# A change to a kernel

A Trainium2 kernel in raw Bass. Each change is traced through the code before it is run; then its result is given, and at the end why.

## The inputs

From the reference program:

~~~python
kernel_name = 'mk_perceiver_d2_seqx_r4_79e72f'
~~~

The reference program's inputs, by name, type and shape:

~~~text
x: float32 [1, 128, 512]
ctx_2048: float32 [1, 12544, 512]
mask_BxSx4224_bf0: bool [1, 128, 1056]
L0_xattn_W_fc: float32 [512, 512]
L0_xattn_b_fc: float32 [512]
L0_xattn_W_q: float32 [512, 512]
L0_xattn_b_q: float32 [512]
L0_xattn_W_k: float32 [512, 512]
L0_xattn_b_k: float32 [512]
L0_xattn_W_v: float32 [512, 512, 1, 1]
L0_xattn_b_v: float32 [512]
L0_attn_log_decay: float32 [16]
L0_attn_Wq: float32 [512, 512]
L0_attn_Wk: float32 [512, 512]
L0_attn_Wv: float32 [512, 512]
L0_attn_Wo: float32 [512, 512]
L0_attn_Wg1: float32 [512, 32]
L0_attn_Wg2: float32 [32, 512]
L0_attn_norm_w: float32 [512]
L0_ffn_gate_w: float32 [16, 512]
L0_ffn_w_gate: float32 [16, 512, 352]
L0_ffn_w_up: float32 [16, 512, 352]
L0_ffn_w_down: float32 [16, 352, 512]
L0_ffn_sw_gate: float32 [512, 704]
L0_ffn_sw_up: float32 [512, 704]
L0_ffn_sw_down: float32 [704, 512]
L1_xattn_wq: float32 [512, 512]
L1_xattn_wk: float32 [512, 512]
L1_xattn_wv: float32 [512, 512]
L1_xattn_wo: float32 [512, 512]
L1_attn_W_in: float32 [1024, 512]
L1_attn_W_out: float32 [512, 1024]
L1_attn_A_theta: float32 [2, 512, 16]
L1_attn_B_real: float32 [2, 512, 16]
L1_attn_B_imag: float32 [2, 512, 16]
L1_attn_C_real: float32 [2, 512, 16]
L1_attn_C_imag: float32 [2, 512, 16]
L1_attn_norm_w: float32 [512]
L1_ffn_w_up: float32 [1024, 512]
L1_ffn_w_down: float32 [512, 1024]
~~~

## The kernel

This version passes the check below. Parts that the changes do not touch are left out, as marked.

~~~python
from contextlib import ExitStack
import concourse.bass as bass
from concourse import mybir
ALU = mybir.AluOpType
ACT = mybir.ActivationFunctionType
AX = mybir.AxisListType
F32 = mybir.dt.float32
F32R = mybir.dt.float32r
BF16 = mybir.dt.bfloat16
P = 128
D = 512
KC = D // P
H = 16
DH = D // H
HG = 4
NG = H // HG
CT = 512
EPS = 1e-5
E = 16
TOPK = 4
I = 352
NE = E + 2
# ... lines 23 to 25 left out
I2 = 1024
MAGIC = 12582912.0
I32 = mybir.dt.int32
# ... lines 29 to 31 left out
def perceiver_kernel(nc, x_in, ctx_in, ctxT_in, WfcT_in, WqT_in, WkT_in, WvT_in, bcol_in, rows_in,
# ... lines 33 to 35 left out
    NTOK = ctx_in.shape[0]
    FULL = NTOK // CT
    TAIL = NTOK - FULL * CT
    NCH = FULL + 1
    assert TAIL % P == 0 and 0 < TAIL < CT and FULL % 2 == 0
    ctx = ExitStack()
    with ctx:
        def sb(name, shape, dt=F32):
            return ctx.enter_context(nc.sbuf_tensor(name, shape, dt))
        sems = {}
        def S(name):
            if name not in sems:
                sems[name] = ctx.enter_context(nc.semaphore(name))
            return sems[name]
        SC = [ctx.enter_context(nc.psum_tensor(f"scores{j}", [P, 512], F32)) for j in range(4)]
        TB = ctx.enter_context(nc.psum_tensor("turned", [P, 512], F32))
        PVB = ctx.enter_context(nc.psum_tensor("weighted", [P, 512], F32))
        GB = [ctx.enter_context(nc.psum_tensor(f"gemm{j}", [P, 512], F32)) for j in range(2)]
        BANKS = [*SC, TB, PVB, *GB]
        Wfc = [sb(f"wfc_{p}", [P, KC, D], F32R) for p in ("hi", "lo")]
        Wk = [sb(f"wk_{p}", [P, KC, D], F32R) for p in ("hi", "lo")]
        Wv = [sb(f"wv_{p}", [P, KC, D], F32R) for p in ("hi", "lo")]
        cx = [sb(f"ctx_{p}", [P, KC, CT], F32R) for p in ("hi", "lo")]
        sup = [sb(f"sup_{p}", [P, KC, CT], F32R) for p in ("hi", "lo")]
        kk = [sb(f"k_{p}", [P, NG, CT], F32R) for p in ("hi", "lo")]
# ... lines 61 to 64 left out
        def ar(at, *dims):
            n = 1
            for d in dims:
                n *= d
            assert at + n <= AR
            v = arena[:, at:at + n]
            if len(dims) == 2:
                v = v.rearrange("p (a b) -> p a b", a=dims[0])
            if len(dims) == 3:
                v = v.rearrange("p (a b c) -> p a b c", a=dims[0], b=dims[1])
            return v
# ... lines 76 to 83 left out
        ra = ar(12800, D)
        rb = ar(12288, D)
        w32 = {"k": ar(4096, KC, D), "v": ar(6144, KC, D), "fc": ar(8192, KC, D), "q": ar(10240, KC, D)}
        A_w = {"q": ar(0, KC, D), "k": ar(2048, KC, D), "v": ar(6144, KC, D), "o": ar(8704, KC, D)}
        A_g2 = arena[0:DH, 8192:8704]
        A_q, A_k, A_v, A_s = ar(10752, NG, P), ar(11264, NG, P), ar(11776, D), ar(12288, D)
        A_row = ar(12800, D)
        EW = 2 * KC * I + 3 * D
        e_gate = [ar(EW * i, KC, I) for i in range(3)]
        e_up = [ar(EW * i + KC * I, KC, I) for i in range(3)]
# ... lines 94 to 106 stand in the diff
        S_row, S_t = ar(14336, D), ar(13824, D)
# ... lines 108 to 114 stand in the diff
        xT = sb("xT", [P, KC, P])
        bcol = sb("bcol", [P, 3, KC])
        ldb = sb("log_decay", [P, H])
# ... lines 118 to 122 left out
        nb = [sb(f"nbias{i}", [P, H]) for i in range(2)]
# ... lines 124 to 129 left out
        diff = sb("distance", [P, P])
        low = sb("lower", [P, 16, 16])
        wt = sb("route", [P, NE])
        pr = sb("route_probs", [P, E])
        c1 = sb("cols", [P, H])
# ... lines 135 to 152 left out
        def ge(eng, sem, value):
            if isinstance(value, int) and value <= 0:
                return
            eng.wait_ge(sem, value)
# ... lines 157 to 169 left out
        def _(sp):
            def load(dst, src, name):
                sp.dma_start(dst, src).then_inc(S(name), 16)
            def load_w(dst, src, name):
                load(dst, src.rearrange("(c p) n -> p c n", p=P), name)
# ... lines 175 to 187 stand in the diff
            for r, part in enumerate((kk[0], kk[1], kk[0])):
# ... lines 189 to 225 left out
            sp.wait_ge(S("ctx_lo_ready"), NCH)
            load_w(A_w["q"], A_Wq, "a_wq")
            sp.wait_ge(S("sup_lo_ready"), KC * NCH)
            load_w(A_w["k"], A_Wk, "a_wk")
            sp.wait_ge(S("pv_done"), NG * FULL)
# ... lines 231 to 239 stand in the diff
                sp.dma_start(e_gate[i], one(eg_in).rearrange("(c p) n -> p c n", p=P)).then_inc(name, 16)
# ... lines 241 to 244 left out
            sp.wait_ge(S("a_projected"), 2)
# ... lines 246 to 252 stand in the diff
                    sp.wait_ge(S("down_done"), i * 3 + k + 1)
# ... lines 254 to 316 stand in the diff
                    .then_inc(S("ctx_lo_ready"), 1)
            def body(s, n_proj, n_att, n_prev, odd=None, n_next=CT):
                c = s + 1
                if n_proj:
                    for f in range(KC):
                        pool.wait_ge(S("sup_hi_ready"), KC * c + f + 1)
# ... lines 323 to 330 stand in the diff
            pool.wait_ge(S("decays_ready"), H)
            dv = decayT.rearrange("p j g c -> p (j g) c")
            pool.affine_select(out=dv, in_=dv, compare_op=ALU.is_ge, fill=0.0, base=0,
                               pattern=[[0, H], [1, P]], channel_multiplier=-1).then_inc(S("decays_masked"), 1)
# ... lines 335 to 337 left out
                body(i * 2 + 2, CT, CT, CT, 0)
# ... lines 339 to 367 stand in the diff
                        .then_inc(S("decays_ready"), 1)
            def evacuate(c, u, n):
                act.wait_ge(S("gemm_done"), NU * c + u + 1)
                bank = GB[u % 2]
                if u < 4:
                    ge(act, S("sup_lo_ready"), KC * (c - 1) + u + 1)
                    act.activation(sup32[:, u, 0:n], bank[:, 0:n], ACT.Relu,
                                   bias=bcol[:, 0, u:u + 1]).then_inc(S("unit_evacuated"), 1)
                elif u < 8:
# ... lines 377 to 381 left out
                    act.activation(kk[0][:, g, 0:n], bank[:, 0:n], ACT.Identity,
                                   bias=bcol[:, 2, g:g + 1]).then_inc(S("unit_evacuated"), 1)
                else:
                    t = u - 8
# ... lines 386 to 392 stand in the diff
                par = s % 2 if isinstance(s, int) else odd
                parity["c"] = 1 - par
                c = s + 1
                for g in range(NG):
                    first = isinstance(c, int) and c == 0
# ... lines 398 to 455 left out
            expert_turned(15, 0)
# ... lines 457 to 475 stand in the diff
        @block.tensor
        def _(pe):
# ... lines 478 to 481 left out
            pe.wait_ge(S("ident_ready"), 1)
# ... lines 483 to 500 left out
            def projection(c, u, n, order=None):
# ... lines 502 to 506 left out
                if u < 4:
# ... lines 508 to 512 left out
                    mms = [(bank[:, 0:n], Wfc[a][:, d, cols], cx[b][:, d, 0:n])
                           for d in range(KC) for a, b in ((0, 0), (0, 1), (1, 0))]
                elif u < 8:
                    cols = slice((u - 4) * P, (u - 3) * P)
# ... lines 517 to 530 stand in the diff
# ... lines 531 to 617 left out
            def product(bank, lhs, rhs, n=D):
                for c in range(KC):
                    last = pe.matmul(bank[:, 0:n], lhs[:, c, :], rhs[:, c, :], start=(c == 0), stop=(c == KC - 1))
                return last
            def product_T(bank, w, x):
                for m in range(KC):
                    for c in range(KC):
                        last = pe.matmul(bank[:, m * P:(m + 1) * P], w[:, c, m * P:(m + 1) * P], x[:, c, :],
                                         start=(c == 0), stop=(c == KC - 1))
                return last
# ... lines 628 to 631 left out
            product_T(SC[0], A_w["q"], xT[:]).then_inc(S("a_projected"), 1)
            pe.wait_ge(S("a_wk"), 16)
            product_T(SC[1], A_w["k"], xT[:]).then_inc(S("a_projected"), 1)
            pe.wait_ge(S("a_wv"), 16)
            product(SC[2], xT[:], A_w["v"]).then_inc(S("a_projected"), 1)
            pe.wait_ge(S("small_weights"), 32)
            for c in range(KC):
                last = pe.matmul(SC[3][0:DH, 0:P], A_g1[:, c, :], xT[:, c, :], start=(c == 0), stop=(c == KC - 1))
            last.then_inc(S("a_g1_done"), 1)
# ... lines 641 to 647 stand in the diff
                    rows = slice(DH * j, DH * j + DH)
                    last = pe.matmul(AB[j][:, g * P:(g + 1) * P], A_k[rows, g, :], A_q[rows, g, :],
# ... lines 650 to 656 stand in the diff
            last.then_inc(S("a_o_done"), 1)
# ... lines 658 to 664 stand in the diff
            pe.wait_ge(S("xT_ready"), 3)
            product(SC[3], xT[:], E_g[:], E).then_inc(S("logits_done"), 1)
            UB = [SC[3], PVB, GB[0]]
            def gate_up(e, k, n):
# ... lines 669 to 673 left out
                product(UB[k], xT[:], e_up[k], I).then_inc(S("gate_up_done"), 1)
# ... lines 675 to 703 left out
# ... lines 704 to 756 stand in the diff
            pe.wait_ge(S("c_wo"), 16)
            product(SC[2], xT[:], C_w["o"]).then_inc(S("c_out_done"), 1)
# ... lines 759 to 768 left out
            pe.wait_ge(S("s_wout"), 16)
# ... lines 770 to 772 left out
            def total(n):
# ... lines 774 to 798 stand in the diff
            last.then_inc(S("ffn_done"), 1)
        @block.vector
        def _(dve):
# ... lines 802 to 816 left out
            def layernorm(dst, src, name):
                link(dve.bn_stats(stat[:], src))
                link(dve.bn_aggr(mv[:], stat[:]))
# ... lines 820 to 827 stand in the diff
                    dve.wait_ge(S("dbg"), 16 * i)
            dve.memset(nb1[1][:], 1e30)
# ... lines 830 to 833 left out
# ... lines 834 to 845 stand in the diff
            dve.tensor_copy(xT[:], TB[:].rearrange("p (c n) -> p c n", c=KC)).then_inc(S("refT_ready"), 1)
            def ctx_hi(c, n):
                dve.wait_ge(S("ctx_loaded"), 16 * (c + 1))
                ge(dve, S("gemm_done"), NU * (c - 1) + 4)
# ... lines 850 to 856 stand in the diff
                dve.wait_ge(S("q_hi_ready"), NG)
                for m in range(NG):
                    dve.scalar_tensor_tensor(out=kk[1][:, m, 0:P], in0=SC[1][:, m * P:(m + 1) * P],
                                             scalar=bcol[:, 1, m:m + 1], in1=kk[0][:, m, 0:P],
                                             op0=ALU.add, op1=ALU.subtract).then_inc(S("q_lo_ready"), 1)
            def unit(c, u, n):
                if u < 4:
                    dve.wait_ge(S("unit_evacuated"), NU * c + u + 1)
                    dve.tensor_copy(sup[0][:, u, 0:n], sup32[:, u, 0:n]).then_inc(S("sup_hi_ready"), 1)
                elif u < 8:
                    g = u - 4
                    dve.wait_ge(S("unit_evacuated"), NU * c + u + 1)
                    dve.scalar_tensor_tensor(out=kk[1][:, g, 0:n], in0=GB[u % 2][:, 0:n],
                                             scalar=bcol[:, 2, g:g + 1], in1=kk[0][:, g, 0:n],
                                             op0=ALU.add, op1=ALU.subtract).then_inc(S("k_lo_ready"), 1)
# ... lines 872 to 937 left out
            def norm_and_turn(i, bank):
                layernorm(xn[:], xa[:], "xn_ready")
                dve.wait_ge(S("xn_turned"), i + 1)
                dve.tensor_copy(xT[:], bank[:].rearrange("p (c n) -> p c n", c=KC)).then_inc(S("xT_ready"), 1)
            def flat(v):
                return v.rearrange("p a b -> p (a b)")
            norm_and_turn(1, TB)
            def silu(dst, bank, n):
                dve.wait_ge(S("a_tanh"), n)
# ... lines 947 to 954 stand in the diff
                dj = flat(decayT[:, j, :, :])
# ... lines 956 to 961 left out
            link(dve.reduce_sum(c1[:], A_s.rearrange("p (h i) -> p h i", h=H), AX.X))
            link(dve.tensor_scalar(c1[:], c1[:], 1.0 / DH, EPS, ALU.mult, ALU.add))
# ... lines 964 to 976 stand in the diff
            link(dve.reduce_max(c1[:, 0:1], SC[3][:, 0:E], AX.X))
            dve.tensor_scalar(c1[:, 0:1], c1[:, 0:1], -1.0, None, ALU.mult).then_inc(S("route_nmax_ready"), 1)
# ... lines 979 to 997 left out
            def hidden(e, k):
                dve.wait_ge(S("mid_tanh"), e + 1)
                dve.tensor_scalar(mid[k], mid[k], 0.5, 0.5, ALU.mult, ALU.add).then_inc(S("mid_sigmoid"), 1)
# ... lines 1001 to 1009 left out
            dve.wait_ge(S("down_done"), NE)
# ... lines 1011 to 1024 stand in the diff
                dve.wait_ge(S("c_max_done"), c + 1)
                dve.scalar_tensor_tensor(out=nb1[odd][:], in0=q1[:], scalar=-SCALE1, in1=nb1[1 - odd][:],
                                         op0=ALU.mult, op1=ALU.min).then_inc(S("c_nbias_low"), 1)
# ... lines 1028 to 1036 stand in the diff
                dve.wait_ge(S("c_pv_done"), c + 1)
# ... lines 1038 to 1064 stand in the diff
            dve.wait_ge(S("s_xi_done"), 1)
# ... lines 1066 to 1070 left out
            link(dve.tensor_tensor(xa[:], xa[:], xn[:], ALU.add))
# ... lines 1072 to 1078 stand in the diff
            snapshot(5)
# ... lines 1080 to 1094 left out
            def quantize(n, name):
                y = had[1][:, 0:n]
                link(dve.tensor_reduce(q1[:], y, AX.X, ALU.max, apply_absolute_value=True))
                link(dve.tensor_scalar(q1[:], q1[:], 1e-5, None, ALU.max))
                link(dve.reciprocal(c1[:, 0:1], q1[:]))
                link(dve.tensor_scalar(c1[:, 0:1], c1[:, 0:1], 127.0, None, ALU.mult))
                link(dve.tensor_scalar(y, y, c1[:, 0:1], MAGIC, ALU.mult, ALU.add))
                link(dve.tensor_scalar(y, y, -MAGIC, 127.0, ALU.add, ALU.min))
                dve.tensor_scalar(y, y, -127.0, None, ALU.max).then_inc(S(name), 1)
            def ternary(w, parts, i, name):
                w2 = flat(w)
                link(dve.reciprocal(wri[:, i:i + 1], wsc[:, i:i + 1]))
                link(dve.tensor_scalar(w2, w2, wri[:, i:i + 1], MAGIC, ALU.mult, ALU.add))
                link(dve.tensor_scalar(w2, w2, -MAGIC, 1.0, ALU.add, ALU.min))
                for p, (dst, src) in enumerate(parts):
                    last = dve.tensor_scalar(dst, src, -1.0, None, ALU.max)
                last.then_inc(S(name), 1)
            def mean_abs(w, i, name):
# ... lines 1113 to 1116 left out
                link(dve.tensor_scalar(wsc[:, i:i + 1], SC[3][:, i:i + 1], 1.0 / (D * I2), 1e-5, ALU.mult, ALU.max))
# ... lines 1118 to 1129 stand in the diff
            for half in range(2):
                last = dve.tensor_scalar(had[1][:, half * D:(half + 1) * D], GB[half][:], c2[:, 0:1], 0.0,
                                         ALU.mult, ALU.max)
# ... lines 1133 to 1150 stand in the diff
    g = lambda name: np.ascontiguousarray(np.asarray(a[name]))
# ... lines 1152 to 1154 left out
    Wv = np.asarray(a["L0_xattn_W_v"]).reshape(D, D)
# ... lines 1156 to 1177 left out
def kernel(**inputs):
# ... lines 1179 to 1183 left out
    for name, a in _layout(inputs):
        arrays[f"in_{name}"] = a
        args.append(nc.dram_tensor(f"in_{name}", a.shape, _mybir.dt.from_np(a.dtype), kind="ExternalInput").ap())
# ... lines 1187 to 1190 left out
~~~

## The check

Each version is built for the chip and then run in the instruction-level simulator with its race detector on. The run must end, and the outputs must be finite and agree with the reference within bounds. A version can fail by a data race, a semaphore race, a deadlock, NaN or inf, wrong values, a read of memory that it has not written, or a refusal by the build. The simulator fills memory that was never written with NaN and refuses most reads of bytes that still belong to an earlier tile.

## Change 1, to the kernel above

~~~diff
--- before.py
+++ after.py
@@ -94,13 +94,14 @@
         e_down = [ar(EW * i + 2 * KC * I, 3, D) for i in range(3)]
         mid = [ar(3 * EW + I * i, I) for i in range(3)]
         midT = [ar(3 * EW + 3 * I + 3 * P * i, 3, P) for i in range(3)]
-        C_w = {"q": ar(0, KC, D), "k": ar(2048, KC, D), "v": ar(4352, KC, D), "o": ar(6400, KC, D)}
-        C_ctx = [ar(0, KC, D), ar(2048, KC, D)]
-        C_ctxT = [ar(8704, KC, CT), ar(10752, KC, CT)]
-        C_v, C_k = ar(4352, D), ar(4864, KC, P)
+        C_w = {"q": ar(0, KC, D), "k": ar(8704, KC, D), "v": ar(10752, KC, D), "o": ar(8704, KC, D)}
+        C_ctx = [ar(6400, KC, D), ar(0, KC, D)]
+        C_ctxT = [ar(2048, KC, CT), ar(4352, KC, CT)]
         C_p = [ar(12800, CT), ar(13312, CT)]
-        C_pT = [ar(13824, CT), ar(14336, CT)]
-        C_q = ar(14848, KC, P)
+        C_v, C_q, C_k = ar(13824, D), ar(14336, KC, P), ar(14848, KC, P)
+        C_Tparts, C_parts = [cx, Wfc], [sup, Wk]
+        C_pparts = [[kk[x][:, i, :] for x in range(2)] for i in range(2)]
+        C_qparts = [Wv[x][:, :, 0:P] for x in range(2)]
         S_b, S_c = ar(5376, 2, NC8, DS), ar(5632, 2, NC8, DS)
         S_in, S_out = ar(8704, KC, I2), ar(0, NC8, D)
         S_y = ar(12800, NC8, P)
@@ -108,7 +109,6 @@
         U32, D32 = ar(4096, KC, I2), ar(8704, NC8, D)
         had = [ar(12800, I2), ar(13824, I2)]
         ident = sb("ident", [P, P])
-        identb = sb("identb", [P, P], BF16)
         ones = sb("ones", [P, P])
         xa = sb("xa", [P, D])
         xn = sb("xn", [P, D])
@@ -175,13 +175,13 @@
             load(xa[:], x_in, "x_loaded")
             load_w(w32["fc"], WfcT_in, "wfc_loaded")
             load_w(ctx32, ctxT_in[:, 0:CT], "ctx_loaded")
-            load(ra, rows_in[0, :].partition_broadcast(P), "bfc_row_loaded")
-            load(bcol[:], bcol_in, "bcol_loaded")
+            load(ra, rows_in[0, :].partition_broadcast(P), "biases_loaded")
+            load(bcol[:], bcol_in, "biases_loaded")
             load_w(w32["q"], WqT_in, "wq_loaded")
             load_w(w32["k"], WkT_in, "wk_loaded")
             load_w(w32["v"], WvT_in, "wv_loaded")
-            load(rb, rows_in[1, :].partition_broadcast(P), "bv_row_loaded")
-            load(ldb[:], ld_in.partition_broadcast(P), "ld_loaded")
+            load(rb, rows_in[1, :].partition_broadcast(P), "bv_decay_loaded")
+            load(ldb[:], ld_in.partition_broadcast(P), "bv_decay_loaded")
             sp.wait_ge(S("q_hi_ready"), NG)
             sp.wait_ge(S("q_lo_ready"), NG)
             qs = qstack[:].rearrange("p (g j) n -> p g j n", j=HG)
@@ -231,9 +231,9 @@
             load_w(A_w["v"], A_Wv, "a_wv")
             sp.wait_ge(S("weighted_read"), NCH)
             load(A_g2, A_Wg2, "a_g2")
-            load_w(A_w["o"], A_Wo, "a_wo")
+            load_w(A_w["o"], A_Wo, "a_out_weights")
             sp.wait_ge(S("rescaled"), NCH)
-            load(A_row, rows_in[2, :].partition_broadcast(P), "a_row")
+            load(A_row, rows_in[2, :].partition_broadcast(P), "a_out_weights")
             def load_expert(e, i):
                 one = (lambda w: w[e]) if isinstance(e, int) else (lambda w: w[bass.ds(e, 1)].squeeze(0))
                 name = S(f"expert_loaded{i}")
@@ -246,7 +246,7 @@
             load_expert(0, 0)
             sp.wait_ge(S("a_gate_done"), 1)
             load_expert(1, 1)
-            sp.wait_ge(S("x2_ready"), 1)
+            sp.wait_ge(S("x_ready"), 1)
             load_expert(2, 2)
             with sp.Fori(0, NE // 3 - 1) as i:
                 for k in range(3):
@@ -254,63 +254,67 @@
                     load_expert(i * 3 + (k + 3), k)
             sp.wait_ge(S("down_done"), NE - 2)
             load_w(C_w["q"], C_wqT, "c_wq")
+            load_w(C_ctxT[0], ctxT_in[:, 0:CT], "c_ctxT_loaded0")
+            sp.wait_ge(S("down_done"), NE - 1)
+            load_w(C_ctxT[1], ctxT_in[:, CT:2 * CT], "c_ctxT_loaded1")
+            load_w(C_ctx[0], ctx_in[0:CT, :], "c_ctx_loaded0")
+            sp.wait_ge(S("down_done"), NE)
             load_w(C_w["k"], C_wkT, "c_wk")
-            sp.wait_ge(S("down_done"), NE - 1)
             load_w(C_w["v"], C_wvT, "c_wv")
-            load_w(C_w["o"], C_woT, "c_wo")
-            sp.wait_ge(S("down_done"), NE)
+            sp.wait_ge(S("c_projected"), 1)
+            load_w(C_ctx[1], ctx_in[CT:2 * CT, :], "c_ctx_loaded1")
             def load_ctx(c, n, odd):
                 at = c * CT
                 sl = slice(at, at + n) if isinstance(at, int) else bass.ds(at, n)
-                ge(sp, S("c_scores_done"), c - 1)
+                sp.wait_ge(S("c_ctxT_lo"), c - 1)
                 sp.dma_start(C_ctxT[odd][:, :, 0:n], ctxT_in[:, sl].rearrange("(c p) n -> p c n", p=P))\
                     .then_inc(S(f"c_ctxT_loaded{odd}"), 16)
-                ge(sp, S("c_pv_done"), c - 1)
-                if isinstance(c, int) and c == 0:
-                    sp.wait_ge(S("c_qkv_done"), 1)
+                sp.wait_ge(S("c_ctx_lo"), c - 1)
                 sp.dma_start(C_ctx[odd][:, 0:n // P, :], ctx_in[sl, :].rearrange("(t p) d -> p t d", p=P))\
                     .then_inc(S(f"c_ctx_loaded{odd}"), 16)
-            load_ctx(0, CT, 0)
-            load_ctx(1, CT, 1)
-            load(S_b, S_B, "s_bc")
-            load(S_c, S_C, "s_bc")
-            with sp.Fori(0, (FULL - 2) // 2) as i:
-                load_ctx(i * 2 + 2, CT, 0)
-                load_ctx(i * 2 + 3, CT, 1)
+            load_ctx(2, CT, 0)
+            load_ctx(3, CT, 1)
+            sp.wait_ge(S("c_projected"), 2)
+            load_w(C_w["o"], C_woT, "c_wo")
+            with sp.Fori(0, (FULL - 4) // 2) as i:
+                load_ctx(i * 2 + 4, CT, 0)
+                load_ctx(i * 2 + 5, CT, 1)
             load_ctx(FULL, TAIL, 0)
+            sp.wait_ge(S("c_ctxT_lo"), NCH)
+            sp.wait_ge(S("c_ctx_lo"), NCH)
             sp.wait_ge(S("c_scores_done"), NCH)
+            load_w(S_out, S_WoutT, "s_wout")
+            load(S_b, S_B, "s_small")
+            load(S_c, S_C, "s_small")
+            sp.wait_ge(S("c_out_done"), 1)
             load_w(S_in, S_WinT, "s_win")
-            sp.wait_ge(S("c_pv_done"), NCH)
-            load_w(S_out, S_WoutT, "s_wout")
-            load(S_row, rows_in[3, :].partition_broadcast(P), "s_row")
-            sp.wait_ge(S("x4_ready"), 1)
+            load(S_row, rows_in[3, :].partition_broadcast(P), "s_small")
+            sp.wait_ge(S("x_ready"), 2)
             sp.wait_ge(S("coef_ready"), 1)
             load_w(U32, up_in, "up_loaded")
             sp.wait_ge(S("s_xi_done"), 1)
             load_w(D32, down_in, "down_loaded")
-            sp.wait_ge(S("x6_ready"), 1)
+            sp.wait_ge(S("x_ready"), 3)
             sp.dma_start(out, xa[:]).then_inc(S("stored"), 16)
             sp.wait_ge(S("stored"), 16)
         @block.gpsimd
         def _(pool):
-            pool.memset(ident[:], 0.0).then_inc(S("ident_zero"), 1)
-            pool.wait_ge(S("ident_zero"), 1)
+            pool.memset(ident[:], 0.0).then_inc(S("pool_linked"), 1)
+            pool.wait_ge(S("pool_linked"), 1)
             pool.affine_select(out=ident[:], in_=ident[:], compare_op=ALU.not_equal, fill=1.0, base=0,
                                pattern=[[-1, P]], channel_multiplier=1).then_inc(S("ident_ready"), 1)
-            pool.iota(diff[:].bitcast(I32), pattern=[[1, P]], base=0, channel_multiplier=-1).then_inc(S("iota_ready"), 1)
-            pool.wait_ge(S("iota_ready"), 1)
-            pool.tensor_copy(diff[:], diff[:].bitcast(I32)).then_inc(S("distance_float"), 1)
-            pool.wait_ge(S("distance_float"), 1)
+            pool.iota(diff[:].bitcast(I32), pattern=[[1, P]], base=0, channel_multiplier=-1).then_inc(S("pool_linked"), 1)
+            pool.wait_ge(S("pool_linked"), 2)
+            pool.tensor_copy(diff[:], diff[:].bitcast(I32)).then_inc(S("pool_linked"), 1)
+            pool.wait_ge(S("pool_linked"), 3)
             pool.tensor_scalar(diff[:], diff[:], 0.0, None, ALU.max).then_inc(S("distance_ready"), 1)
-            pool.memset(ones[:], 1.0).then_inc(S("ones_ready"), 1)
-            pool.memset(low[:], 1.0).then_inc(S("low_ones"), 1)
-            pool.wait_ge(S("low_ones"), 1)
+            pool.memset(ones[:], 1.0)
+            pool.memset(low[:], 1.0).then_inc(S("pool_linked"), 1)
+            pool.wait_ge(S("pool_linked"), 4)
             pool.affine_select(out=low[:], in_=low[:], compare_op=ALU.is_gt, fill=0.0, base=0,
                                pattern=[[1, 16], [-1, 16]], channel_multiplier=0).then_inc(S("low_ready"), 1)
-            pool.wait_ge(S("ident_ready"), 1)
-            pool.tensor_copy(identb[:], ident[:]).then_inc(S("identb_ready"), 1)
-            pool.wait_ge(S("wk_hi_ready"), 1)
-            pool.tensor_tensor(Wk[1][:], w32["k"], Wk[0][:], ALU.subtract).then_inc(S("wk_lo_ready"), 1)
+            pool.wait_ge(S("w_hi_ready"), 2)
+            pool.tensor_tensor(Wk[1][:], w32["k"], Wk[0][:], ALU.subtract).then_inc(S("w_lo_ready"), 1)
             def ctx_lo(c, n):
                 pool.wait_ge(S("ctx_hi_ready"), c + 1)
                 pool.tensor_tensor(cx[1][:, :, 0:n], ctx32[:, :, 0:n], cx[0][:, :, 0:n], ALU.subtract)\
@@ -323,8 +327,8 @@
                         pool.tensor_tensor(sup[1][:, f, 0:n_proj], sup32[:, f, 0:n_proj], sup[0][:, f, 0:n_proj],
                                            ALU.subtract).then_inc(S("sup_lo_ready"), 1)
                     if isinstance(c, int) and c == 0:
-                        pool.wait_ge(S("wv_hi_ready"), 1)
-                        pool.tensor_tensor(Wv[1][:], w32["v"], Wv[0][:], ALU.subtract).then_inc(S("wv_lo_ready"), 1)
+                        pool.wait_ge(S("w_hi_ready"), 3)
+                        pool.tensor_tensor(Wv[1][:], w32["v"], Wv[0][:], ALU.subtract).then_inc(S("w_lo_ready"), 1)
                     if n_next:
                         ctx_lo(c + 1, n_next)
             body(-1, CT, 0, 0)
@@ -339,29 +343,42 @@
             body(FULL - 3, CT, CT, CT)
             body(FULL - 2, CT, CT, CT, n_next=TAIL)
             body(FULL - 1, TAIL, CT, CT, n_next=0)
-            if dbg is not None:
-                for n in range(len(dbg)):
-                    pool.wait_ge(S(f"snap{n + 1}"), 1)
-                    pool.dma_start(dbg[n], xa[:]).then_inc(S("dbg"), 16)
+            def pool_snap(n):
+                if dbg is not None and len(dbg) >= n:
+                    pool.wait_ge(S(f"snap{n}"), 1)
+                    pool.dma_start(dbg[n - 1], xa[:]).then_inc(S("dbg"), 16)
+            pool_snap(1)
+            pool_snap(2)
+            pool_snap(3)
+            def c_ctxT_lo(c, n, odd):
+                pool.wait_ge(S("c_ctxT_hi"), c + 1)
+                pool.tensor_tensor(C_Tparts[odd][1][:, :, 0:n], C_ctxT[odd][:, :, 0:n], C_Tparts[odd][0][:, :, 0:n],
+                                   ALU.subtract).then_inc(S("c_ctxT_lo"), 1)
+            with pool.Fori(0, FULL // 2) as i:
+                c_ctxT_lo(i * 2, CT, 0)
+                c_ctxT_lo(i * 2 + 1, CT, 1)
+            c_ctxT_lo(FULL, TAIL, 0)
+            pool_snap(4)
+            pool_snap(5)
         @block.scalar
         def _(act):
             act.wait_ge(S("wfc_loaded"), 16)
-            act.activation(Wfc[0][:], w32["fc"], ACT.Copy).then_inc(S("wfc_hi_ready"), 1)
+            act.activation(Wfc[0][:], w32["fc"], ACT.Copy).then_inc(S("w_hi_ready"), 1)
             act.wait_ge(S("ctx_loaded"), 16)
             act.activation(cx[0][:], ctx32, ACT.Copy).then_inc(S("ctx_hi_ready"), 1)
             act.wait_ge(S("wk_loaded"), 16)
-            act.activation(Wk[0][:], w32["k"], ACT.Copy).then_inc(S("wk_hi_ready"), 1)
-            act.wait_ge(S("bcol_loaded"), 16)
+            act.activation(Wk[0][:], w32["k"], ACT.Copy).then_inc(S("w_hi_ready"), 1)
+            act.wait_ge(S("biases_loaded"), 32)
             def wv_hi():
                 act.wait_ge(S("wv_loaded"), 16)
-                act.activation(Wv[0][:], w32["v"], ACT.Copy).then_inc(S("wv_hi_ready"), 1)
+                act.activation(Wv[0][:], w32["v"], ACT.Copy).then_inc(S("w_hi_ready"), 1)
             def q_hi():
                 act.wait_ge(S("q_done"), 1)
                 for m in range(NG):
                     act.activation(kk[0][:, m, 0:P], SC[1][:, m * P:(m + 1) * P], ACT.Identity,
                                    bias=bcol[:, 1, m:m + 1]).then_inc(S("q_hi_ready"), 1)
             def decays():
-                act.wait_ge(S("ld_loaded"), 16)
+                act.wait_ge(S("bv_decay_loaded"), 32)
                 act.wait_ge(S("distance_ready"), 1)
                 for h in range(H):
                     act.activation(decayT[:, h % HG, h // HG, :], diff[:], ACT.Exp, scale=ldb[:, h:h + 1])\
@@ -386,7 +403,7 @@
                     if not unit_live(u, n):
                         return
                     if isinstance(c, int) and c <= 1:
-                        act.wait_ge(S("wk_lo_ready" if c == 0 else "wv_lo_ready"), 1)
+                        act.wait_ge(S("w_lo_ready"), c + 1)
                     ge(act, S("pv_done"), NG * (c - 1))
                     act.activation(vv_of(c)[:, t, :], bank[:, :], ACT.Copy).then_inc(S("unit_evacuated"), 1)
             def body(s, n_proj, n_att, n_prev, odd=None):
@@ -457,19 +474,47 @@
             expert_tanh(17, 2)
             expert_turned(16, 1)
             expert_turned(17, 2)
-            def attend(c, n, odd, first=False):
+            def c_ctxT_hi(c, n, odd, fills):
+                act.wait_ge(S(f"c_ctxT_loaded{odd}"), fills * 16)
+                ge(act, S("c_scores_done"), c - 1)
+                act.activation(C_Tparts[odd][0][:, :, 0:n], C_ctxT[odd][:, :, 0:n], ACT.Copy)\
+                    .then_inc(S("c_ctxT_hi"), 1)
+            def c_ctx_hi(c, n, odd, fills):
+                act.wait_ge(S(f"c_ctx_loaded{odd}"), fills * 16)
+                ge(act, S("c_pv_done"), c - 1)
+                act.activation(C_parts[odd][0][:, 0:n // P, :], C_ctx[odd][:, 0:n // P, :], ACT.Copy)\
+                    .then_inc(S("c_ctx_hi"), 1)
+            def attend(c, n, odd):
                 act.wait_ge(S("c_nbias_ready"), c + 1)
                 ge(act, S("c_turn_done"), c - 1)
                 act.activation(C_p[odd][:, 0:n], SC[odd][:, 0:n], ACT.Exp, bias=nb1[odd][:], scale=SCALE1,
                                accum_out=lc1[odd][:]).then_inc(S("c_exp_done"), 1)
                 act.activation(f1[odd][:], df1[:], ACT.Exp).then_inc(S("c_factor_ready"), 1)
+            act.wait_ge(S("down_done"), NE)
+            c_ctxT_hi(0, CT, 0, 1)
+            act.wait_ge(S("c_projected"), 1)
+            act.activation(C_qparts[0], SC[2][:].rearrange("p (c n) -> p c n", c=KC), ACT.Copy)\
+                .then_inc(S("c_q_hi"), 1)
+            c_ctxT_hi(1, CT, 1, 1)
+            c_ctx_hi(0, CT, 0, 1)
             attend(0, CT, 0)
+            c_ctxT_hi(2, CT, 0, 2)
+            c_ctx_hi(1, CT, 1, 1)
             attend(1, CT, 1)
+            c_ctxT_hi(3, CT, 1, 2)
+            c_ctx_hi(2, CT, 0, 2)
             attend(2, CT, 0)
             with act.Fori(0, FULL // 2 - 2) as i:
+                c_ctxT_hi(i * 2 + 4, CT, 0, i + 3)
+                c_ctx_hi(i * 2 + 3, CT, 1, i + 2)
                 attend(i * 2 + 3, CT, 1)
+                c_ctxT_hi(i * 2 + 5, CT, 1, i + 3)
+                c_ctx_hi(i * 2 + 4, CT, 0, i + 3)
                 attend(i * 2 + 4, CT, 0)
+            c_ctxT_hi(FULL, TAIL, 0, FULL // 2 + 1)
+            c_ctx_hi(FULL - 1, CT, 1, FULL // 2)
             attend(FULL - 1, CT, 1)
+            c_ctx_hi(FULL, TAIL, 0, FULL // 2 + 1)
             attend(FULL, TAIL + P, 0)
             act.wait_ge(S("s_out_done"), 1)
             act.activation(S_t, SC[2][:], ACT.Square, accum_out=c1[:, 0:1]).then_inc(S("s_squares"), 1)
@@ -517,14 +562,14 @@
                     if u == 4:
                         pe.wait_ge(S("sup_hi_ready"), KC * (c + 1) - 1)
                         if isinstance(c, int) and c == 0:
-                            pe.wait_ge(S("wk_lo_ready"), 1)
+                            pe.wait_ge(S("w_lo_ready"), 1)
                     mms = [(bank[:, 0:n], Wk[a][:, d, cols], sup[b][:, d, 0:n])
                            for ds in (range(KC - 1), (KC - 1,)) for a, b in ((0, 0), (1, 0)) for d in ds]
                     mms += [(bank[:, 0:n], Wk[0][:, d, cols], sup[1][:, d, 0:n]) for d in range(KC)]
                 else:
                     cols = slice((u - 8) * P, (u - 7) * P)
                     if u == 8 and isinstance(c, int) and c == 0:
-                        pe.wait_ge(S("wv_lo_ready"), 1)
+                        pe.wait_ge(S("w_lo_ready"), 2)
                     mms = [(bank[:, :], sup[a][:, d, cols], Wv[b][:, d, :])
                            for d in range(KC) for a, b in ((0, 0), (0, 1), (1, 0))]
                 which = range(12) if order is None else range(6 * order, 6 * order + 6)
@@ -641,7 +686,7 @@
             pe.wait_ge(S("a_g1T_ready"), 1)
             pe.wait_ge(S("a_g2"), 16)
             pe.matmul(TB[:], A_g1T[:], A_g2, start=True, stop=True).then_inc(S("a_gate_done"), 1)
-            pe.wait_ge(S("a_k_ready"), 1)
+            pe.wait_ge(S("a_silu_done"), 1)
             AB = [GB[0], GB[1], PVB, SC[3]]
             for g in range(NG):
                 for j in range(HG):
@@ -650,7 +695,7 @@
                                      start=True, stop=True)
             last.then_inc(S("a_scores_done"), 1)
             pe.wait_ge(S("a_decayed"), HG)
-            pe.wait_ge(S("a_v_ready"), 1)
+            pe.wait_ge(S("a_silu_done"), 2)
             for h in range(H):
                 last = pe.matmul(SC[1][:, h * DH:(h + 1) * DH], decayT[:, h % HG, h // HG, :],
                                  A_v[:, h * DH:(h + 1) * DH], start=True, stop=True)
@@ -658,7 +703,7 @@
             pe.wait_ge(S("a_normed"), 1)
             turn4(SC[2], xn[:], "a_turned")
             pe.wait_ge(S("a_oT_ready"), 1)
-            pe.wait_ge(S("a_wo"), 16)
+            pe.wait_ge(S("a_out_weights"), 32)
             product(TB, xT[:], A_w["o"]).then_inc(S("a_out_done"), 1)
             pe.wait_ge(S("xn_ready"), 3)
             turn4(SC[0], xn[:], "xn_turned")
@@ -704,53 +749,61 @@
             turn4(TB, xn[:], "xn_turned")
             pe.wait_ge(S("xT_ready"), 4)
             pe.wait_ge(S("c_wq"), 16)
-            product_T(SC[0], C_w["q"], xT[:]).then_inc(S("c_q_done"), 1)
-            pe.wait_ge(S("c_wk"), 16)
-            product_T(SC[1], C_w["k"], xT[:]).then_inc(S("c_k_done"), 1)
-            pe.wait_ge(S("c_wv"), 16)
-            product(SC[2], xT[:], C_w["v"]).then_inc(S("c_qkv_done"), 1)
-            pe.wait_ge(S("c_qkv_ready"), 3)
-            def c_scores(c, n, odd, fills):
-                pe.wait_ge(S(f"c_ctxT_loaded{odd}"), fills * 16)
+            product_T(SC[2], C_w["q"], xT[:]).then_inc(S("c_projected"), 1)
+            TT = [TB, GB[0]]
+            VB = [PVB, GB[1]]
+            THREE = ((0, 0), (1, 0), (0, 1))
+            def c_scores(c, n, odd):
+                pe.wait_ge(S("c_ctxT_lo"), c + 1)
                 ge(pe, S("c_exp_done"), c - 1)
-                for d in range(KC):
-                    last = pe.matmul(SC[odd][:, 0:n], C_q[:, d, :], C_ctxT[odd][:, d, 0:n],
-                                     start=(d == 0), stop=(d == KC - 1))
                 if n < CT:
+                    pe.wait_ge(S("c_qkv_ready"), 3)
                     for d in range(KC):
-                        last = pe.matmul(SC[odd][:, n:n + P], C_q[:, d, :], C_k[:, d, :],
-                                         start=(d == 0), stop=(d == KC - 1))
+                        pe.matmul(SC[odd][:, n:n + P], C_q[:, d, :], C_k[:, d, :],
+                                  start=(d == 0), stop=(d == KC - 1))
+                for i, (a, b) in enumerate(THREE):
+                    for d in range(KC):
+                        last = pe.matmul(SC[odd][:, 0:n], C_qparts[a][:, d, :], C_Tparts[odd][b][:, d, 0:n],
+                                         start=(i == 0 and d == 0), stop=(i == 2 and d == KC - 1))
                 last.then_inc(S("c_scores_done"), 1)
-            def c_values(c, n, odd, fills):
+            def c_turn(c, n, odd):
                 nt = n // P + (1 if n < CT else 0)
                 pe.wait_ge(S("c_exp_done"), c + 1)
                 ge(pe, S("c_pT_ready"), c - 1)
                 for t in range(nt):
                     last = pe.transpose(TT[odd][:, t * P:(t + 1) * P], C_p[odd][:, t * P:(t + 1) * P], ident[:])
                 last.then_inc(S("c_turn_done"), 1)
+            def c_values(c, n, odd):
                 pe.wait_ge(S("c_pT_ready"), c + 1)
-                pe.wait_ge(S(f"c_ctx_loaded{odd}"), fills * 16)
+                pe.wait_ge(S("c_ctx_lo"), c + 1)
                 ge(pe, S("c_summed"), c - 1)
-                for t in range(nt):
-                    v = C_ctx[odd][:, t, :] if t < n // P else C_v
-                    last = pe.matmul(VB[odd][:], C_pT[odd][:, t * P:(t + 1) * P], v, start=(t == 0), stop=(t == nt - 1))
+                mms = [(C_pparts[odd][a][:, t * P:(t + 1) * P], C_parts[odd][b][:, t, :])
+                       for a, b in THREE for t in range(n // P)]
+                if n < CT:
+                    mms.append((diff[:], C_v))
+                for i, (l, r) in enumerate(mms):
+                    last = pe.matmul(VB[odd][:], l, r, start=(i == 0), stop=(i == len(mms) - 1))
                 last.then_inc(S("c_pv_done"), 1)
-            TT = [TB, GB[0]]
-            VB = [PVB, GB[1]]
-            def c_pair(c, fills):
-                c_scores(c + 1, CT, 1, fills)
-                c_values(c, CT, 0, fills)
-                c_scores(c + 2, CT, 0, fills + 1)
-                c_values(c + 1, CT, 1, fills)
-            c_scores(0, CT, 0, 1)
-            c_pair(0, 1)
+            def c_chunk(c, odd):
+                c_turn(c, CT, odd)
+                c_scores(c + 1, CT, 1 - odd)
+                c_values(c, CT, odd)
+            pe.wait_ge(S("c_q_parts"), 1)
+            c_scores(0, CT, 0)
+            pe.wait_ge(S("c_wk"), 16)
+            product_T(SC[3], C_w["k"], xT[:]).then_inc(S("c_projected"), 1)
+            pe.wait_ge(S("c_wv"), 16)
+            product(SC[2], xT[:], C_w["v"]).then_inc(S("c_projected"), 1)
+            for c in range(3):
+                c_chunk(c, c % 2)
             with pe.Fori(0, FULL // 2 - 2) as i:
-                c_pair(i * 2 + 2, i + 2)
-            c_scores(FULL - 1, CT, 1, FULL // 2)
-            c_values(FULL - 2, CT, 0, FULL // 2)
-            c_scores(FULL, TAIL, 0, FULL // 2 + 1)
-            c_values(FULL - 1, CT, 1, FULL // 2)
-            c_values(FULL, TAIL, 0, FULL // 2 + 1)
+                c_chunk(i * 2 + 3, 1)
+                c_chunk(i * 2 + 4, 0)
+            c_turn(FULL - 1, CT, 1)
+            c_scores(FULL, TAIL, 0)
+            c_values(FULL - 1, CT, 1)
+            c_turn(FULL, TAIL, 0)
+            c_values(FULL, TAIL, 0)
             pe.wait_ge(S("c_normed"), 1)
             turn4(SC[1], xn[:], "c_o_turned")
             pe.wait_ge(S("c_oT_ready"), 1)
@@ -774,25 +827,25 @@
                 pe.wait_ge(S("abs_sums"), n + 1)
                 pe.matmul(SC[3][:, n:n + 1], ones[:], wab[:, n:n + 1], start=True, stop=True)\
                     .then_inc(S("abs_total"), 1)
-            pe.wait_ge(S("up_quantized"), 1)
+            pe.wait_ge(S("quantized"), 1)
             for c in range(KC):
                 last = pe.transpose(SC[0][:, c * P:(c + 1) * P], had[1][:, c * P:(c + 1) * P], ident[:])
-            last.then_inc(S("up_turned"), 1)
+            last.then_inc(S("quantized_turned"), 1)
             total(0)
-            pe.wait_ge(S("up_qT_ready"), 1)
-            pe.wait_ge(S("up_ternary"), 1)
+            pe.wait_ge(S("qT_ready"), 1)
+            pe.wait_ge(S("ternary_ready"), 1)
             for half in range(2):
                 for c in range(KC):
                     last = pe.matmul(GB[half][:], cx[0][:, c, 0:P], Wfc[half][:, c, :],
                                      start=(c == 0), stop=(c == KC - 1))
             last.then_inc(S("up_done"), 1)
-            pe.wait_ge(S("down_quantized"), 1)
+            pe.wait_ge(S("quantized"), 2)
             for m in range(NC8):
                 last = pe.transpose(SC[m // 4][:, (m % 4) * P:(m % 4 + 1) * P], had[1][:, m * P:(m + 1) * P], ident[:])
-            last.then_inc(S("down_turned"), 1)
+            last.then_inc(S("quantized_turned"), 1)
             total(1)
-            pe.wait_ge(S("down_qT_ready"), 1)
-            pe.wait_ge(S("down_ternary"), 1)
+            pe.wait_ge(S("qT_ready"), 2)
+            pe.wait_ge(S("ternary_ready"), 2)
             for m in range(NC8):
                 last = pe.matmul(TB[:], sup[m // 4][:, m % 4, 0:P], Wk[m // 4][:, m % 4, :],
                                  start=(m == 0), stop=(m == NC8 - 1))
@@ -820,8 +873,7 @@
                 link(dve.tensor_scalar(mv[:, 1:2], mv[:, 1:2], EPS, None, ALU.add))
                 inverse_sqrt(rstd[:], mv[:, 1:2])
                 dve.tensor_scalar(dst, src, mv[:, 0:1], rstd[:, 0:1], ALU.subtract, ALU.mult).then_inc(S(name), 1)
-            for b, v in ((nb[1], 1e30),):
-                dve.memset(b[:], v).then_inc(S("nbias_start"), 1)
+            dve.memset(nb[1][:], 1e30)
             def snapshot(i):
                 if dbg is not None and len(dbg) >= i:
                     dve.memset(q1[:], 0.0).then_inc(S(f"snap{i}"), 1)
@@ -834,12 +886,12 @@
             layernorm(xn[:], xa[:], "xn_ready")
             dve.wait_ge(S("xn_turned"), 1)
             dve.tensor_copy(xT[:], TB[:].rearrange("p (c n) -> p c n", c=KC)).then_inc(S("xT_ready"), 1)
-            dve.wait_ge(S("wfc_hi_ready"), 1)
+            dve.wait_ge(S("w_hi_ready"), 1)
             dve.tensor_tensor(Wfc[1][:], w32["fc"], Wfc[0][:], ALU.subtract).then_inc(S("wfc_lo_ready"), 1)
             dve.wait_ge(S("ctx_hi_ready"), 1)
             dve.tensor_tensor(cx[1][:], ctx32, cx[0][:], ALU.subtract).then_inc(S("ctx_lo_ready"), 1)
             dve.wait_ge(S("ref_done"), 1)
-            dve.wait_ge(S("bfc_row_loaded"), 16)
+            dve.wait_ge(S("biases_loaded"), 32)
             link(dve.tensor_tensor(xn[:], SC[0][:], ra, ALU.add))
             dve.tensor_scalar(xn[:], xn[:], 0.0, None, ALU.max).then_inc(S("ref_ready"), 1)
             dve.wait_ge(S("ref_turned"), 1)
@@ -850,7 +902,7 @@
                 dve.tensor_copy(cx[0][:, :, 0:n], ctx32[:, :, 0:n]).then_inc(S("ctx_hi_ready"), 1)
             dve.wait_ge(S("ref_ready"), 1)
             link(dve.tensor_tensor(xa[:], xa[:], xn[:], ALU.add))
-            dve.wait_ge(S("bv_row_loaded"), 16)
+            dve.wait_ge(S("bv_decay_loaded"), 32)
             link(dve.tensor_tensor(xa[:], xa[:], rb, ALU.add))
             dve.memset(oT, 0.0)
             def q_lo():
@@ -947,8 +999,8 @@
                 link(dve.tensor_scalar(dst, dst, 0.5, 0.5, ALU.mult, ALU.add))
                 return dve.tensor_tensor(dst, dst, bank[:], ALU.mult)
             link(silu(flat(A_q), SC[0], 1))
-            silu(flat(A_k), SC[1], 2).then_inc(S("a_k_ready"), 1)
-            silu(A_v, SC[2], 3).then_inc(S("a_v_ready"), 1)
+            silu(flat(A_k), SC[1], 2).then_inc(S("a_silu_done"), 1)
+            silu(A_v, SC[2], 3).then_inc(S("a_silu_done"), 1)
             dve.wait_ge(S("a_scores_done"), 1)
             dve.wait_ge(S("decays_masked"), 1)
             for j, bank in enumerate((GB[0], GB[1], PVB, SC[3])):
@@ -964,13 +1016,13 @@
             inverse_sqrt(c2[:], c1[:])
             x3 = xn[:].rearrange("p (h i) -> p h i", h=H)
             link(dve.tensor_tensor(x3, x3, c2[:].unsqueeze(2).broadcast_to([P, H, DH]), ALU.mult))
-            dve.wait_ge(S("a_row"), 16)
+            dve.wait_ge(S("a_out_weights"), 32)
             dve.tensor_tensor(xn[:], xn[:], A_row, ALU.mult).then_inc(S("a_normed"), 1)
             dve.wait_ge(S("a_turned"), 1)
             dve.tensor_copy(xT[:], SC[2][:].rearrange("p (c n) -> p c n", c=KC)).then_inc(S("a_oT_ready"), 1)
             dve.wait_ge(S("a_out_done"), 1)
             link(dve.tensor_tensor(xa[:], xa[:], TB[:], ALU.add))
-            dve.memset(c1[:, 0:1], 0.0).then_inc(S("x2_ready"), 1)
+            dve.memset(c1[:, 0:1], 0.0).then_inc(S("x_ready"), 1)
             snapshot(2)
             norm_and_turn(2, SC[0])
             dve.wait_ge(S("logits_done"), 1)
@@ -1011,14 +1063,17 @@
             link(dve.tensor_tensor(xa[:], xa[:], GB[1][:], ALU.add))
             snapshot(3)
             norm_and_turn(3, TB)
-            dve.wait_ge(S("c_q_done"), 1)
-            dve.tensor_copy(flat(C_q), SC[0][:]).then_inc(S("c_qkv_ready"), 1)
-            dve.wait_ge(S("c_qkv_done"), 1)
-            dve.tensor_copy(flat(C_k), SC[1][:]).then_inc(S("c_qkv_ready"), 1)
-            dve.tensor_copy(C_v, SC[2][:]).then_inc(S("c_qkv_ready"), 1)
+            dve.wait_ge(S("c_q_hi"), 1)
+            dve.tensor_tensor(C_qparts[1], SC[2][:].rearrange("p (c n) -> p c n", c=KC), C_qparts[0],
+                              ALU.subtract).then_inc(S("c_q_parts"), 1)
+            dve.tensor_copy(flat(C_q), SC[2][:]).then_inc(S("c_qkv_ready"), 1)
             link(dve.memset(xn[:], 0.0))
             TT = [TB, GB[0]]
             VB = [PVB, GB[1]]
+            def c_ctx_lo(c, n, odd):
+                dve.wait_ge(S("c_ctx_hi"), c + 1)
+                dve.tensor_tensor(C_parts[odd][1][:, 0:n // P, :], C_ctx[odd][:, 0:n // P, :],
+                                  C_parts[odd][0][:, 0:n // P, :], ALU.subtract).then_inc(S("c_ctx_lo"), 1)
             def running_max(c, n, odd):
                 dve.wait_ge(S("c_scores_done"), c + 1)
                 dve.reduce_max(q1[:], SC[odd][:, 0:n], AX.X).then_inc(S("c_max_done"), 1)
@@ -1028,9 +1083,16 @@
                 dve.wait_ge(S("c_nbias_low"), c + 1)
                 ge(dve, S("c_factor_ready"), c)
                 dve.tensor_tensor(df1[:], nb1[odd][:], nb1[1 - odd][:], ALU.subtract).then_inc(S("c_nbias_ready"), 1)
-            def summed(c, n, odd):
+            def turned(c, n, odd):
                 dve.wait_ge(S("c_turn_done"), c + 1)
-                dve.tensor_copy(C_pT[odd][:, 0:n], TT[odd][:, 0:n]).then_inc(S("c_pT_ready"), 1)
+                hi, lo = C_pparts[odd]
+                dve.tensor_copy(hi[:, 0:n], TT[odd][:, 0:n]).then_inc(S("c_pT_hi"), 1)
+                dve.wait_ge(S("c_pT_hi"), c + 1)
+                last = dve.tensor_tensor(lo[:, 0:n], TT[odd][:, 0:n], hi[:, 0:n], ALU.subtract)
+                if n < CT:
+                    last = dve.tensor_copy(diff[:], TT[odd][:, n:n + P])
+                last.then_inc(S("c_pT_ready"), 1)
+            def summed(c, odd):
                 dve.wait_ge(S("c_factor_ready"), c + 1)
                 dve.scalar_tensor_tensor(out=ls1[:], in0=ls1[:], scalar=f1[odd][:], in1=lc1[odd][:],
                                          op0=ALU.mult, op1=ALU.add)
@@ -1038,27 +1100,37 @@
                 dve.scalar_tensor_tensor(out=xn[:], in0=xn[:], scalar=f1[odd][:], in1=VB[odd][:],
                                          op0=ALU.mult, op1=ALU.add).then_inc(S("c_summed"), 1)
                 dve.wait_ge(S("c_summed"), c + 1)
+            def c_chunk(c, odd):
+                turned(c, CT, odd)
+                running_max(c + 1, CT, 1 - odd)
+                c_ctx_lo(c + 1, CT, 1 - odd)
+                summed(c, odd)
             running_max(0, CT, 0)
-            with dve.Fori(0, (FULL - 2) // 2) as i:
-                running_max(i * 2 + 1, CT, 1)
-                summed(i * 2, CT, 0)
-                running_max(i * 2 + 2, CT, 0)
-                summed(i * 2 + 1, CT, 1)
-            running_max(FULL - 1, CT, 1)
-            summed(FULL - 2, CT, 0)
+            c_ctx_lo(0, CT, 0)
+            dve.wait_ge(S("c_projected"), 2)
+            dve.tensor_copy(flat(C_k), SC[3][:]).then_inc(S("c_qkv_ready"), 1)
+            dve.wait_ge(S("c_projected"), 3)
+            dve.tensor_copy(C_v, SC[2][:]).then_inc(S("c_qkv_ready"), 1)
+            c_chunk(0, 0)
+            with dve.Fori(0, FULL // 2 - 1) as i:
+                c_chunk(i * 2 + 1, 1)
+                c_chunk(i * 2 + 2, 0)
+            turned(FULL - 1, CT, 1)
             running_max(FULL, TAIL + P, 0)
-            summed(FULL - 1, CT, 1)
-            summed(FULL, TAIL + P, 0)
+            c_ctx_lo(FULL, TAIL, 0)
+            summed(FULL - 1, 1)
+            turned(FULL, TAIL, 0)
+            summed(FULL, 0)
             link(dve.reciprocal(ls1[:], ls1[:]))
             dve.tensor_scalar(xn[:], xn[:], ls1[:], None, ALU.mult).then_inc(S("c_normed"), 1)
             dve.wait_ge(S("c_o_turned"), 1)
             dve.tensor_copy(xT[:], SC[1][:].rearrange("p (c n) -> p c n", c=KC)).then_inc(S("c_oT_ready"), 1)
             dve.wait_ge(S("c_out_done"), 1)
             link(dve.tensor_tensor(xa[:], xa[:], SC[2][:], ALU.add))
-            dve.memset(c1[:, 0:1], 0.0).then_inc(S("x4_ready"), 1)
+            dve.memset(c1[:, 0:1], 0.0).then_inc(S("x_ready"), 1)
             snapshot(4)
             norm_and_turn(4, TB)
-            dve.wait_ge(S("s_bc"), 32)
+            dve.wait_ge(S("s_small"), 48)
             link(dve.tensor_tensor(S_b, S_b, S_c, ALU.mult))
             link(dve.tensor_tensor(S_b[:, 0, :, :], S_b[:, 0, :, :], S_b[:, 1, :, :], ALU.subtract))
             dve.reduce_sum(coef[:], S_b[:, 0, :, :], AX.X).then_inc(S("coef_ready"), 1)
@@ -1072,7 +1144,7 @@
             dve.wait_ge(S("s_squares"), 1)
             link(dve.tensor_scalar(c1[:, 0:1], c1[:, 0:1], 1.0 / D, F32_EPS, ALU.mult, ALU.add))
             inverse_sqrt(c2[:, 0:1], c1[:, 0:1])
-            dve.wait_ge(S("s_row"), 16)
+            dve.wait_ge(S("s_small"), 48)
             link(dve.scalar_tensor_tensor(out=xn[:], in0=SC[2][:], scalar=c2[:, 0:1], in1=S_row,
                                           op0=ALU.mult, op1=ALU.mult))
             link(dve.tensor_tensor(xa[:], xa[:], xn[:], ALU.add))
@@ -1118,12 +1190,12 @@
             layernorm(xn[:], xa[:], "xn_ready")
             dve.wait_ge(S("xn_ready"), 6)
             hadamard(xn[:], D)
-            quantize(D, "up_quantized")
-            dve.wait_ge(S("up_turned"), 1)
+            quantize(D, "quantized")
+            dve.wait_ge(S("quantized_turned"), 1)
             dve.tensor_copy(cx[0][:, :, 0:P], SC[0][:].rearrange("p (c n) -> p c n", c=KC))\
-                .then_inc(S("up_qT_ready"), 1)
+                .then_inc(S("qT_ready"), 1)
             mean_abs(U32, 0, "up_loaded")
-            ternary(U32, [(Wfc[i][:], U32[:, :, i * D:(i + 1) * D]) for i in range(2)], 0, "up_ternary")
+            ternary(U32, [(Wfc[i][:], U32[:, :, i * D:(i + 1) * D]) for i in range(2)], 0, "ternary_ready")
             link(dve.tensor_tensor(c2[:, 0:1], q1[:], wsc[:, 0:1], ALU.mult))
             link(dve.tensor_scalar(c2[:, 0:1], c2[:, 0:1], 1.0 / 127.0, None, ALU.mult))
             dve.wait_ge(S("up_done"), 1)
@@ -1133,18 +1205,18 @@
             link(last)
             link(dve.tensor_tensor(U32[:, 0, :], had[1], had[1], ALU.mult))
             hadamard(U32[:, 0, :], I2)
-            quantize(I2, "down_quantized")
-            dve.wait_ge(S("down_turned"), 1)
+            quantize(I2, "quantized")
+            dve.wait_ge(S("quantized_turned"), 2)
             for half in range(2):
                 last = dve.tensor_copy(sup[half][:, :, 0:P], SC[half][:].rearrange("p (c n) -> p c n", c=KC))
-            last.then_inc(S("down_qT_ready"), 1)
+            last.then_inc(S("qT_ready"), 1)
             mean_abs(D32, 1, "down_loaded")
-            ternary(D32, [(Wk[i][:], D32[:, KC * i:KC * i + KC, :]) for i in range(2)], 1, "down_ternary")
+            ternary(D32, [(Wk[i][:], D32[:, KC * i:KC * i + KC, :]) for i in range(2)], 1, "ternary_ready")
             link(dve.tensor_tensor(c2[:, 0:1], q1[:], wsc[:, 1:2], ALU.mult))
             link(dve.tensor_scalar(c2[:, 0:1], c2[:, 0:1], 1.0 / 127.0, None, ALU.mult))
             dve.wait_ge(S("ffn_done"), 1)
             dve.scalar_tensor_tensor(out=xa[:], in0=TB[:], scalar=c2[:, 0:1], in1=xa[:],
-                                     op0=ALU.mult, op1=ALU.add).then_inc(S("x6_ready"), 1)
+                                     op0=ALU.mult, op1=ALU.add).then_inc(S("x_ready"), 1)
 def _layout(a):
     import numpy as np
     t = lambda name: np.ascontiguousarray(np.asarray(a[name]).T)
~~~

### Trace

1. Hunks in diff order.
   - Arena: `C_w`, `C_ctx`, `C_ctxT`, `C_v`, `C_q` and `C_k` move. hi/lo views are added on `cx`, `Wfc`, `sup`, `Wk`, `kk` and `Wv`. `identb` is dropped.
   - SP: load semaphores merge (`biases_loaded`, `bv_decay_loaded`, `a_out_weights`, `s_small`), `x_ready` replaces x2/x4/x6, and the chunk loading is reordered.
   - Pool: `pool_linked` replaces four semaphores, `w_hi_ready`/`w_lo_ready` merge, and `c_ctxT_lo` is added.
   - ACT: merged waits, plus `c_ctxT_hi`, `c_ctx_hi` and `C_qparts[0]`.
   - PE: merged waits; q is projected into SC[2], k into SC[3] and v into SC[2]; scores and values take three products.
   - DVE: `C_qparts[1]`, C_q, C_k, C_v, `turned`, `c_ctx_lo`, and new chunk loops; the `quantized`, `qT_ready` and `ternary_ready` names merge.

2. Merged load semaphores. `biases_loaded` has two DMAs and both waiters ask for 32. `bv_decay_loaded` is the same. `a_out_weights` has two DMAs and 32 on PE and DVE. `s_small` has three DMAs and both waits are 48. Every wait asks for the full total, so a partial DMA count cannot satisfy one. These close.

3. Merged compute semaphores. `w_hi_ready` rises only on ACT, in the order fc, k, v; waits are DVE 1, Pool 2, Pool 3. `w_lo_ready` rises only on Pool, k then v; PE waits 1 and 2, ACT waits c+1. `x_ready` is only DVE, waits 1, 2, 3. `quantized`, `quantized_turned`, `qT_ready` and `ternary_ready` each have one producer engine and waits 1 then 2. `pool_linked` goes 1, 2, 3, 4, each waited before the dependent Pool instruction. `ones_ready`, `identb_ready` and `nbias_start` lose their increments; no printed line waits for them.

4. Arena against the experts. EW = 2*4*352 + 1536 = 4352, so the slots are 0–4352, 4352–8704 and 8704–13056. After `down_done` 16, expert 15 in slot 0 is finished: q takes 0–2048 and ctxT[0] 2048–4096. After 17: ctxT[1] takes 4352–6400 and ctx[0] 6400–8448, in slot 1. After 18: k takes 8704–10752 and v 10752–12800. C_ctx[1] overwrites q at 0–2048 after `c_projected` 1, the q product. C_w["o"] overwrites k after `c_projected` 2, the k product. The highest end is C_k at 15360, the same end that C_q had before. This closes.

5. Chunk buffer reuse. `load_ctx(2)` waits `c_ctxT_lo` >= 1, which follows hi(0) and lo(0), the two readers of C_ctxT[0]. Its ctx half waits `c_ctx_lo` >= 1. Then `c_ctxT_hi(2)` waits `c_scores_done` >= 1, so the PE reads of cx for chunk 0 are over. `c_ctx_hi(2)` waits `c_pv_done` >= 1. A middle chunk 5: hi waits fill i+3 = 3 with i=0 on parity 1 (chunks 1, 3, 5), which is right. Last chunk FULL: fill FULL//2+1, right. S_out at 0–4096 is loaded after both lo counts reach NCH; S_in waits `c_out_done`.

6. Could the start deadlock? ACT does hi(0), q hi, hi(1), ctx hi(0), attend(0). PE waits `c_q_parts` and `c_ctxT_lo` 1, then issues scores(0), k and v. DVE does the q parts, max(0), `c_ctx_lo(0)`, then copies C_k and C_v. Chunk 0 then needs scores(1) on PE, which needs `c_ctxT_lo` 2, from hi(1). hi(2) needs load(2), already released. SP's load_ctx(3) needs `c_ctx_lo` 2, from DVE chunk 0, whose `c_ctx_hi(1)` needs only the first fill. No cycle appears.

7. `turned`: hi is waited through `c_pT_hi` before lo reads it, so the same-engine read is guarded. Does overwriting `kk` race with values(c-2)? PE issued turn(c) after values(c-1), and the Trainium skill's TensorE page says that matmuls complete in program order, so `c_turn_done` c+1 covers it. Lo has one PSUM input and one SBUF input, which is legal. In the tail, `diff` is copied before `c_pT_ready` rises.

8. Tail scores: columns n to n+P form a complete group, then columns 0 to n start a new group in the same bank. The second start clears bits, not data, and the first group takes no more additions. Values come out right.

9. SC[2] is now used twice on PE, for q and then v. Who reads q there?
   - ACT reads it into `C_qparts[0]` and raises `c_q_hi`.
   - DVE runs `dve.tensor_tensor(C_qparts[1], SC[2]...)` with `.then_inc(S("c_q_parts"), 1)`.
   - DVE then runs `dve.tensor_copy(flat(C_q), SC[2][:]).then_inc(S("c_qkv_ready"), 1)`.

   The last read comes after the instruction that raises `c_q_parts`.

10. What does PE wait for before `product(SC[2], xT[:], C_w["v"])`? In order: `c_q_parts` 1; `c_ctxT_lo` 1 inside c_scores(0), from Pool after ACT's hi(0); `c_wk` 16; `c_wv` 16. `c_scores(0, CT, 0)` has n = CT, so its `c_qkv_ready` 3 branch is not taken, and `ge(c_exp_done, -1)` emits nothing. The two weight loads depend on `down_done` NE only. None of the four follows completion of the C_q copy.

11. Is there an indirect route? `c_ctxT_lo` 1 comes from `c_ctxT_hi` 1, which ACT issues even before its q copy. `c_scores_done` runs from PE to DVE, the wrong direction. `c_qkv_ready` is first waited at the tail chunk, long after v is written. The k product uses SC[3] and delays PE, but delay is not an edge. So DVE's read of SC[2] for C_q and PE's write of v into the same bank and all its partitions are unordered. The Trainium skill's PSUM page asks for guarding by bank and quadrant, and says that a TensorE write against a VectorE read on one bank raises a collision. The former version waited on `c_qkv_ready` 3 and gave q, k and v separate banks.

12. Other PSUM places: SC[3] k is read after `c_projected` 2 and not rewritten before later phases. SC[2] v is read after `c_projected` 3, and the output product into SC[2] follows `c_normed`, later on DVE. SC[odd] is rewritten only after exp(c-2). These close.

13. Weighing: buffers, counts and loops hold. The one fault found is the unordered C_q copy out of SC[2] against the v projection into it. It is present on every schedule as a missing edge, though by timing the copy would usually finish first, so values would likely stay right. The forecast is a report by the race detector on SC[2].

Verdict before the run: it fails with a data race (chance of passing: 11 in 100).

### Result

The version failed with a data race.

~~~text
PsumBankConflict: PSUM bank conflict (core 0): PE WRITE(scores2) and the earlier DVE READ(scores2) both use PSUM bank 2, partitions 0-31, and nothing orders them: the earlier instruction is DVE instruction #1770 and engine PE is only synchronized with DVE instructions through #1769.
Prior Instruction I-5698 : DVE TensorCopy out=[dt.float32@arena_set+14336:[[15360, 128], [1, 512]]] in=[dt.float32@scores2_set:[[512, 128], [1, 512]]]  update:S[c_qkv_ready]++1
Current Instruction I-3897 :  PE Matmult wait:S[c_wv]>=16 out=[dt.float32@scores2_set:[[512, 128], [1, 512]]] in=[dt.float32@arena_set+10752:[[15360, 128], [1, 512]], dt.float32@xT_set:[[512, 128], [1, 128]]] start_tensor_calc=True stop_tensor_calc=False tile_size=(128, 128) tile_position=(0, 0) 
~~~

## Trying a fix

Step 11 of the trace found this fault. The PE Matmult behind `S[c_wv]>=16` writes scores2, while DVE TensorCopy #1770, which raises `c_qkv_ready`, may still be reading it. PE knows DVE only through #1769, likely the `c_q_parts` subtraction. A wait for #1770 must precede the v product.

~~~diff
--- before.py
+++ after.py
@@ -794,4 +794,5 @@
             product_T(SC[3], C_w["k"], xT[:]).then_inc(S("c_projected"), 1)
             pe.wait_ge(S("c_wv"), 16)
+            pe.wait_ge(S("c_qkv_ready"), 1)
             product(SC[2], xT[:], C_w["v"]).then_inc(S("c_projected"), 1)
             for c in range(3):
~~~

The first `c_qkv_ready` increment belongs to the C_q copy, so the wait orders the last read of q before v overwrites SC[2]. That copy needs only the q product and ACT's `c_q_hi`, so no cycle arises. The later increments come from DVE in order, after the counted one, so the lower count is safe. The remaining risk is a fault that this early stop hid in the chunk loops or tail; the printed waits there appear to close. Chance of passing: 85 in 100.

The patched version passed the check.

The pass confirms that the added wait on the q copy removes the missing edge, and that no other fault shows in the simulator; the patched version was not run on a chip. The patch cures the fault. It gives up any overlap of the C_q copy with the v product, which sharing `SC[2]` rules out anyway, and keeps the whole change.

## Why change 1 failed

The deciding rule is in the message and in the Trainium skill's PSUM page: accesses by two engines to one bank and quadrant need a semaphore between them. Before the change q, k and v had a bank each, and PE waited `c_qkv_ready` >= 3 before the scores.

On a chip an overlap would raise `PSUM_COLLISION` and corrupt the read, or v could replace q; whether timing makes them overlap was not run.

The trace in hindsight. The forecast was right, and by the real cause. Steps 9 to 11 decided it, and they hold.

Step 3 rests partly on left-out lines where it says of the dropped semaphores that "no printed line waits for them". Step 13's "by timing the copy would usually finish first" is a guess, not run.

The patched version keeps everything else, so its pass settles in the simulator the doubts on the arena (step 4), refills (step 5), start-up deadlock (step 6), `kk` reuse (step 7) and tail group (step 8). The trace named no second fault.

To carry over. When a change reuses a PSUM bank for a second matmul result, list every read of the first result and check that the writer is ordered, by its own wait or through a chain of waits, after the last read on each engine that reads it. An increment raised by an earlier read does not cover a later read on the same engine.
